# Transformer layer with sliding-window rotary attention, gated feed-forward and spectral mixing

A Trainium2 kernel in raw Bass, and a series of changes to it. Each change is traced through the code, then its result is given.

The kernel computes one transformer layer for eight batches of 512 positions. `batches` makes each engine run the front work of batch 0, then one `body` per batch, then the tail work of batch 7; `body(b, ...)` mixes the attention of b with the front work of b + 1 and the tail work of b - 1, and six of the bodies sit in a loop of three trips. The front normalises `xt`, adds a spectral term and splits queries and keys into three parts that pass through `q_dram` and `k_dram`; the tail does the output projection, the gated feed-forward, a second spectral term in `t_ps` and the store from `x3`. Order between engines comes from semaphores, most of which rise by a fixed amount per batch.

## The inputs

The reference program's inputs, by name, type and shape:

~~~text
L0_attn_x: float32 [8, 512, 128]
L0_attn_wq: float32 [128, 128]
L0_attn_wk: float32 [128, 128]
L0_attn_wv: float32 [128, 128]
L0_attn_wo: float32 [128, 128]
L0_attn_w1: float32 [128, 352]
L0_attn_w2: float32 [352, 128]
L0_attn_w3: float32 [128, 352]
L0_attn_ln1_g: float32 [128]
L0_attn_ln1_b: float32 [128]
L0_attn_ln2_g: float32 [128]
L0_attn_ln2_b: float32 [128]
L0_ffn_theta: float32 [128, 128]
L0_ffn_phi: float32 [128, 128]
L0_ffn_theta_noise: float32 [128, 128]
L0_ffn_phi_noise: float32 [128, 128]
~~~

## The kernel

This version passes the check below. Parts that the changes do not touch are left out, as marked.

~~~python
import math
import concourse.bass as bass
import concourse.mybir as mybir
import numpy as np
from contextlib import ExitStack
FP32 = mybir.dt.float32
BF16 = mybir.dt.bfloat16
ALU = mybir.AluOpType
ACT = mybir.ActivationFunctionType
AX = mybir.AxisListType.X
BATCH, SEQ, DIM = 8, 512, 128
HEADS = 16
HD = DIM // HEADS
HIDDEN = 352
P = 128
TILES = SEQ // P
PAIRS = HEADS // 2
QUADS = HEADS // 4
CHUNKS = [(0, 128), (128, 128), (256, 96)]
EPS = 1e-5
TINY = 1e-19
THETA = 10000.0
SCALE = HD ** -0.5
NEG = -1e30
SLOTS_Q = (0, 0, 0, 1, 1, 2)
SLOTS_K = (0, 1, 2, 0, 1, 0)
SPLIT_ROWS = 16 * len(SLOTS_Q)
SHIFT_ROWS = SPLIT_ROWS + 1
K_DMAS, Q_DMAS = 16 * 3, 16 * 12
A_USES = 7
UNITS = 2 * 4 * QUADS
def build(nc, x, cos_t, sin_t, wq, wk, wv, wo, w1, w2, w3, g1, b1, g2, b2,
          theta, phi, theta_n, phi_n, out):
    ctx = ExitStack()
    with ctx:
        def sb(name, shape, dt=FP32):
            return ctx.enter_context(nc.sbuf_tensor(name, shape, dt))
        def sem(name):
            return ctx.enter_context(nc.semaphore(name))
# ... lines 40 to 109 left out
        s_ps = ctx.enter_context(nc.psum_tensor("s_ps", [P, 3, 512], FP32))
        a_ps = ctx.enter_context(nc.psum_tensor("a_ps", [P, 2, 512], FP32))
        o_ps = ctx.enter_context(nc.psum_tensor("o_ps", [P, 512], FP32))
        f_ps = ctx.enter_context(nc.psum_tensor("f_ps", [P, 512], FP32))
        t_ps = ctx.enter_context(nc.psum_tensor("t_ps", [P, 512], FP32))
# ... lines 115 to 124 left out
        x_mv = sem("x_mv")
        x_negm = sem("x_negm")
        x_lnvar = sem("x_lnvar")
        x_rstd = sem("x_rstd")
# ... lines 129 to 137 left out
        x1_mv = sem("x1_mv")
        x1_negm = sem("x1_negm")
        x1_lnvar = sem("x1_lnvar")
        x1_rstd = sem("x1_rstd")
# ... lines 142 to 156 left out
        k_spilled = sem("k_spilled")
        k_stacked = sem("k_stacked")
        q_stacked = sem("q_stacked")
        max_scores = sem("max_scores")
        max_done = sem("max_done")
# ... lines 162 to 164 left out
        scores = sem("scores")
        exp_done = sem("exp_done")
        masked = sem("masked")
        pv_done = sem("pv_done")
# ... lines 169 to 173 left out
        tail_dve = sem("tail_dve")
        tail_act = sem("tail_act")
        h_stats = sem("h_stats")
        h_mv = sem("h_mv")
# ... lines 178 to 190 left out
        x2_rstd = sem("x2_rstd")
        n3_ready = sem("n3_ready")
        z2_ready = sem("z2_ready")
        lnz2 = sem("lnz2")
        mag2 = sem("mag2")
        x3_ready = sem("x3_ready")
        stored = sem("stored")
        waits_passed = sem("waits_passed")
        q_dram = nc.dram_tensor("q_dram", (3, P, SEQ), BF16).ap()
        k_dram = nc.dram_tensor("k_dram", (PAIRS, 3, 16, SEQ), BF16).ap()
        block = ctx.enter_context(nc.Block())
        N_WEIGHTS = 18
        last = BATCH - 1
        def wait_alone(eng, s, n):
            eng.wait_ge(s, n)
            eng.sem_inc(waits_passed, 1)
        def batches(eng, front, body, tail):
            front(0, 0)
            body(0, 0, True, False)
            with eng.Fori(0, (BATCH - 2) // 2) as pair:
                body(2 * pair + 1, 1, True, True)
                body(2 * pair + 2, 0, True, True)
            body(last, last % 2, False, True)
            tail(last, last % 2)
        @block.sync
        def _(sp):
            for dst, src in (
                (raw[:, 0, :], theta), (raw[:, 1, :], theta_n), (raw[:, 2, :], phi), (raw[:, 3, :], phi_n),
                (wqk[:, 0, :], wq), (wqk[:, 2, :], wk), (wv_sb[:, :], wv), (cos_sb[:, :], cos_t),
                (sin_sb[:, :], sin_t), (wo_sb[:, :], wo), (w1_sb[:, :], w1), (w3_sb[:, :], w3),
                (w2_sb[:, 0:2, :], w2[0:256, :].rearrange("(c p) d -> p c d", p=P)),
                (w2_sb[0:96, 2, :], w2[256:352, :]),
                (gb[:, 0:1], g1), (gb[:, 1:2], b1), (gb[:, 2:3], g2), (gb[:, 3:4], b2),
            ):
                sp.dma_start(dst, src).then_inc(weights_in, 16)
            def front(f, p):
                if not (isinstance(f, int) and f < 2):
                    wait_alone(sp, x1_ready, f - 1)
                sp.dma_start(xt[:, p, :, :], x[f].rearrange("(t p) d -> p t d", p=P)).then_inc(x_in, 16)
                if not (isinstance(f, int) and f < 1):
                    wait_alone(sp, q_stacked, Q_DMAS * f)
                    wait_alone(sp, k_stacked, K_DMAS * f)
                for part, (s, n) in enumerate(((high_ready, 2 * f + 1), (mid_ready, 2 * f + 1), (low_q, f + 1))):
                    sp.wait_ge(s, n)
                    sp.dma_start(q_dram[part], parts[:, 0, part, :]).then_inc(q_spilled, 16)
                wait_alone(sp, q_spilled, 48 * (f + 1))
                if not (isinstance(f, int) and f < 2):
                    sp.wait_ge(pv_done, 16 * (f - 1))
                for j, part in enumerate(SLOTS_Q):
                    for g in range(2):
                        src = q_dram[part].rearrange("(s g d) n -> g d s n", g=2, d=HD)
                        sp.dma_start(qz[16 * j + 8 * g:16 * j + 8 * g + 8, p, :, g, :], src[g]).then_inc(q_stacked, 16)
                for part, (s, n) in enumerate(((high_ready, 2 * f + 2), (mid_ready, 2 * f + 2), (low_k, f + 1))):
                    sp.wait_ge(s, n)
                    sp.dma_start(k_dram[:, part], parts[:, 1, part, :]).then_inc(k_spilled, 16)
                sp.wait_ge(k_spilled, 48 * (f + 1))
                for row, n in ((0, 3), (48, 2), (80, 1)):
                    sp.dma_start(ks[row:row + 16 * n, p, :, :],
                                 k_dram[:, 0:n].rearrange("s a r n -> (a r) s n")).then_inc(k_stacked, 16)
            def body(b, p, has_front, has_tail):
                if has_front:
                    front(b + 1, 1 - p)
                if has_tail:
                    tail(b - 1, 1 - p)
            def tail(w, p):
                wait_alone(sp, x3_ready, w + 1)
                sp.dma_start(out[w].rearrange("(t p) d -> p t d", p=P), x3[:, :, :]).then_inc(stored, 16)
            batches(sp, front, body, tail)
            sp.wait_ge(stored, 16 * BATCH)
        @block.gpsimd
        def _(pool):
            for n, (t, v) in enumerate(((ident, 0.0), (ident_b, 0.0), (band_mask, 0.0), (causal_mask, 0.0))):
                nc.gpsimd.memset(t[:], v).then_inc(consts_made, 1)
            pool.wait_ge(consts_made, 4)
            nc.gpsimd.memset(ks[96:128, :, :, :], 1.0).then_inc(masks_made, 1)
            pool.wait_ge(masks_made, 1)
            for t in (ident, ident_b):
                nc.gpsimd.affine_select(out=t[:, :], in_=t[:, :], compare_op=ALU.not_equal, fill=1.0, base=0,
                                        pattern=[[-1, P]], channel_multiplier=1).then_inc(masks_made, 1)
            nc.gpsimd.affine_select(out=causal_mask[:], in_=causal_mask[:], compare_op=ALU.is_ge, fill=NEG, base=0,
                                    pattern=[[0, 4], [-1, P]], channel_multiplier=1).then_inc(masks_made, 1)
            nc.gpsimd.affine_select(out=band_mask[:], in_=band_mask[:], compare_op=ALU.is_ge, fill=NEG, base=0,
                                    pattern=[[0, 2], [1, 2 * P]], channel_multiplier=-1).then_inc(consts_made, 1)
            pool.wait_ge(consts_made, 5)
            nc.gpsimd.affine_select(out=band_mask[:], in_=band_mask[:], compare_op=ALU.is_ge, fill=NEG, base=P,
                                    pattern=[[0, 2], [-1, 2 * P]], channel_multiplier=1).then_inc(masks_made, 1)
            def norm(dst, src, negm, rs, done):
                for t in range(TILES):
                    ins = nc.gpsimd.tensor_scalar(dst[:, t, :], src[:, t, :], negm[:, t:t + 1], rs[:, t:t + 1],
                                                  ALU.add, ALU.mult)
                ins.then_inc(done, 1)
            def f_n0(f, p):
                pool.wait_ge(x_rstd, f + 1)
                wait_alone(pool, x_negm, f + 1)
                norm(n0, xt[:, p], f_negm[:, 0], f_rs[:, 0], n0_ready)
            def f_yn(f, p):
                pool.wait_ge(rs2_ready, f + 1)
                wait_alone(pool, x1_negm, f + 1)
                norm(yn, x1[:, p], f_negm[:, 1], f_rs[:, 3], yn_ready)
            def f_rope(f, i):
                pool.wait_ge(front_dve, 6 * f + 3 + 2 * i)
                nc.gpsimd.tensor_tensor(roped[:, i, :], rot[:, i, 0, :], rot[:, i, 1, :], ALU.add).then_inc(roped_ready, 1)
            def f_resid_q(f):
                pool.wait_ge(high_ready, 2 * f + 1)
                nc.gpsimd.tensor_tensor(resid[:, 0, :], roped[:, 0, :], parts[:, 0, 0, :], ALU.subtract).then_inc(resid_q, 1)
            def f_low_q(f):
                pool.wait_ge(mid_ready, 2 * f + 1)
                pool.wait_ge(resid_q, f + 1)
                nc.gpsimd.tensor_tensor(parts[:, 0, 2, :], resid[:, 0, :], parts[:, 0, 1, :], ALU.subtract).then_inc(low_q, 1)
            def mask(b, s):
                kt = s % 4
                wait_alone(pool, exp_done, 32 * b + 2 * s + 2)
                own = prob[:, s % 4, :, :, 0:P].rearrange("p a g n -> p (a g) n")
                ins = nc.gpsimd.affine_select(out=own, in_=own, compare_op=ALU.is_ge, fill=0.0, base=0,
                                              pattern=[[0, 4], [1, P]], channel_multiplier=-1)
                if kt < 3:
                    nxt = prob[:, s % 4, :, :, P:2 * P].rearrange("p a g n -> p (a g) n")
                    ins = nc.gpsimd.affine_select(out=nxt, in_=nxt, compare_op=ALU.is_ge, fill=0.0, base=0,
                                                  pattern=[[0, 4], [-1, P]], channel_multiplier=1)
                ins.then_inc(masked, 1)
            def t_n2(w):
                pool.wait_ge(h_rstd, w + 1)
                wait_alone(pool, h_negm, w + 1)
                norm(n2, h, t_negm[:, 0], t_rs[:, 0], n2_ready)
            def t_hx1(w, p):
                pool.wait_ge(tail_dve, 10 * w + 2)
                nc.gpsimd.tensor_tensor(hx1[:, :, :], h[:, :, :], x1[:, p, :, :], ALU.add).then_inc(hx1_ready, 1)
            def t_u(w, c):
                pool.wait_ge(silu_s, 3 * w + c + 1)
                r = CHUNKS[c][1]
                nc.gpsimd.tensor_tensor(act_up[0:r, c % 2, :], up[0:r, c % 2, :], sg[0:r, 2, :], ALU.mult).then_inc(silu_u, 1)
            def t_n3(w):
                pool.wait_ge(x2_rstd, w + 1)
                wait_alone(pool, x2_negm, w + 1)
                norm(n3, x2, t_negm[:, 1], t_rs[:, 1], n3_ready)
            def first(f, p):
                f_n0(f, p)
                f_yn(f, p)
                f_rope(f, 0)
                f_resid_q(f)
                f_low_q(f)
                f_rope(f, 1)
            def body(b, p, has_front, has_tail):
                f, w = b + 1, b - 1
                for s in range(16):
                    if has_front and s == 0:
                        f_n0(f, 1 - p)
                    if has_tail and s == 4:
                        t_hx1(w, 1 - p)
                    if has_front and s == 4:
                        f_yn(f, 1 - p)
                    if has_tail and s in (7, 9, 11):
                        t_u(w, (s - 7) // 2)
                    if has_front and s == 7:
                        f_rope(f, 0)
                    if has_front and s == 8:
                        f_resid_q(f)
                    if has_front and s == 9:
                        f_low_q(f)
                        f_rope(f, 1)
                    if has_tail and s == 4:
                        t_n2(w)
                    if has_tail and s == 13:
                        t_n3(w)
                    mask(b, s)
            def tail(w, p):
                t_hx1(w, p)
                t_n2(w)
                for c in range(3):
                    t_u(w, c)
                t_n3(w)
            batches(pool, first, body, tail)
        @block.scalar
        def _(act):
            act.wait_ge(angles, 6)
            nc.scalar.activation(spec_w[:, 0:P], ang[:, 0, :], ACT.Sin).then_inc(spec_ready, 1)
            nc.scalar.activation(spec_w[:, P:2 * P], ang[:, 1, :], ACT.Sin).then_inc(spec_ready, 1)
            act.preload_act_table_set("natural_log_exp_and_others")
            def rsqrt(dst, tmp, var, lnsem, done, n):
                nc.scalar.activation(tmp, var, ACT.Ln, bias=eps_ap[:, 0:1]).then_inc(lnsem, 1)
                act.wait_ge(lnsem, n)
                nc.scalar.activation(dst, tmp, ACT.Exp, scale=-0.5).then_inc(done, 1)
            def magnitude(dst, tmp, z, lnsem, done, n):
                nc.scalar.activation(tmp, z, ACT.Ln, bias=eps_ap[:, 1:2]).then_inc(lnsem, 1)
                act.wait_ge(lnsem, n)
                nc.scalar.activation(dst, tmp, ACT.Exp, scale=0.5, bias=eps_ap[:, 2:3]).then_inc(done, 1)
            def f_rs0(f):
                act.wait_ge(x_mv, f + 1)
                rsqrt(f_rs[:, 0, :], f_ln[:, 0, :], f_mv[:, 0, :, 1], x_lnvar, x_rstd, f + 1)
            def f_n0T(f):
                act.wait_ge(front_mm, 9 * f + 1)
                nc.scalar.activation(n0T[:, :], f_ps[:, :], ACT.Copy).then_inc(front_act, 1)
            def f_square(f, half):
                act.wait_ge(front_mm, 9 * f + 2 + half)
                nc.scalar.activation(f_sq[:, 2 * half:2 * half + 2, :].rearrange("p t n -> p (t n)"), f_ps[:, :],
                                     ACT.Square).then_inc(front_act, 1)
            def f_mag1(f):
                act.wait_ge(z1_ready, f + 1)
                magnitude(f_mag[:, :, :], f_lz[:, :, :], f_z[:, :, :], lnz1, mag1, f + 1)
            def f_rs1(f):
                act.wait_ge(x1_mv, f + 1)
                rsqrt(f_rs[:, 1, :], f_ln[:, 1, :], f_mv[:, 1, :, 1], x1_lnvar, x1_rstd, f + 1)
            def f_rs2(f):
                act.wait_ge(vy_ready, f + 1)
                rsqrt(f_rs[:, 2, :], f_ln[:, 2, :], f_vyt[:, 1, :], vy_ln, vy_rstd, f + 1)
            def f_high(f, i):
                act.wait_ge(roped_ready, 2 * f + i + 1)
                if not (isinstance(f, int) and f < 1):
                    act.wait_ge(k_spilled if i else q_spilled, 48 * f)
                nc.scalar.activation(parts[:, i, 0, :], roped[:, i, :], ACT.Copy).then_inc(high_ready, 1)
            def f_mid(f, i):
                act.wait_ge(resid_k if i else resid_q, f + 1)
                nc.scalar.activation(parts[:, i, 1, :], resid[:, i, :], ACT.Copy).then_inc(mid_ready, 1)
            def maxT(a, c):
                act.wait_ge(maxT_mm, 4 * a + c + 1)
                if not (isinstance(a, int) and 4 * a + c < 2):
                    act.wait_ge(shift_in, 16 * (4 * a + c - 1))
                nc.scalar.activation(mxT[:, c % 2, :], a_ps[0:16, 1, 0:P], ACT.Copy, scale=-1.0).then_inc(maxT_out, 1)
            def shift(a, p, c):
                act.wait_ge(maxT_out, 4 * a + c + 1)
                dst = qz[SPLIT_ROWS:SHIFT_ROWS, p, 2 * c:2 * c + 2, :, :].rearrange("o s g n -> o (s g n)")
                act.dma_start(dst, mxT[:, c % 2, :]).then_inc(shift_in, 16)
            def exp(b, v):
                kt = (v % 8) // 2
                act.wait_ge(scores, 32 * b + v + 1)
                if not (isinstance(b, int) and 16 * b + v // 2 < 4):
                    act.wait_ge(pv_done, 16 * b + v // 2 - 3)
                n = 2 * P if kt < 3 else P
                bank = s_ps[:, v % 3, 0:2 * n].rearrange("p (g n) -> p g n", g=2)
                nc.scalar.activation(prob[:, (v // 2) % 4, v % 2, :, 0:n], bank, ACT.Exp, scale=SCALE).then_inc(exp_done, 1)
            def o_copy(b, c):
                act.wait_ge(pv_done, 16 * b + 4 * c + 4)
                nc.scalar.activation(o_sb[:, :], o_ps[:, :], ACT.Copy).then_inc(o_out, 1)
            def t_rs0(w):
                act.wait_ge(h_mv, w + 1)
                rsqrt(t_rs[:, 0, :], t_ln[:, 0, :], t_mv[:, 0, :, 1], h_lnvar, h_rstd, w + 1)
            def t_sig(w, c):
                r = CHUNKS[c][1]
                act.wait_ge(tail_dve, 10 * w + 4 + 2 * c)
                nc.scalar.activation(sg[0:r, 0, :], up[0:r, c % 2, :], ACT.Exp, scale=-1.0).then_inc(silu_e, 1)
                act.wait_ge(silu_e, 3 * w + c + 1)
                nc.scalar.activation(sg[0:r, 1, :], sg[0:r, 0, :], ACT.Ln, bias=eps_ap[0:r, 3:4]).then_inc(silu_l, 1)
                act.wait_ge(silu_l, 3 * w + c + 1)
                if c:
                    act.wait_ge(silu_u, 3 * w + c)
                nc.scalar.activation(sg[0:r, 2, :], sg[0:r, 1, :], ACT.Exp, scale=-1.0).then_inc(silu_s, 1)
            def t_rs1(w):
                act.wait_ge(x2_mv, w + 1)
                rsqrt(t_rs[:, 1, :], t_ln[:, 1, :], t_mv[:, 1, :, 1], x2_lnvar, x2_rstd, w + 1)
            def t_n3T(w):
                act.wait_ge(tail_mm, 13 * w + 11)
                nc.scalar.activation(n3T[:, :], t_ps[:, :], ACT.Copy).then_inc(tail_act, 1)
            def t_square(w, half):
                act.wait_ge(tail_mm, 13 * w + 12 + half)
                nc.scalar.activation(t_sq[:, 2 * half:2 * half + 2, :].rearrange("p t n -> p (t n)"), t_ps[:, :],
                                     ACT.Square).then_inc(tail_act, 1)
            def t_mag2(w):
                act.wait_ge(z2_ready, w + 1)
                magnitude(t_mag[:, :, :], t_lz[:, :, :], t_z[:, :, :], lnz2, mag2, w + 1)
            def first(f, p):
                f_rs0(f)
                f_n0T(f)
                f_square(f, 0)
                f_square(f, 1)
                f_mag1(f)
                f_rs1(f)
                f_rs2(f)
                f_high(f, 0)
                f_mid(f, 0)
                f_high(f, 1)
                f_mid(f, 1)
                maxT(f, 0)
                shift(f, p, 0)
# ... lines 464 to 512 left out
            def tail(w, p):
                o_copy(w, 3)
                t_rs0(w)
                for c in range(3):
                    t_sig(w, c)
                t_rs1(w)
                t_n3T(w)
                t_square(w, 0)
                t_square(w, 1)
                t_mag2(w)
            batches(act, first, body, tail)
        @block.vector
        def _(dve):
# ... lines 526 to 553 left out
            def stats(src, st, mv, negm, s_st, s_mv, s_neg, n):
                for t in range(TILES):
                    ins = nc.vector.bn_stats(st[:, t, :], src[:, t, :])
                ins.then_inc(s_st, 1)
                wait_alone(dve, s_st, n)
                for t in range(TILES):
                    ins = nc.vector.bn_aggr(mv[:, t, :], st[:, t, :])
                ins.then_inc(s_mv, 1)
                dve.wait_ge(s_mv, n)
                nc.vector.tensor_scalar(negm, mv[:, :, 0], -1.0, None, ALU.mult).then_inc(s_neg, 1)
            def f_stats0(f, p):
                dve.wait_ge(x_in, 16 * (f + 1))
                stats(xt[:, p], f_st[:, 0], f_mv[:, 0], f_negm[:, 0, :], x_stats, x_mv, x_negm, f + 1)
            def f_x1(f, p):
                dve.wait_ge(front_act, 3 * f + 3)
                nc.vector.tensor_tensor(f_z[:, :, :], f_sq[:, :, 0:P], f_sq[:, :, P:2 * P], ALU.add).then_inc(z1_ready, 1)
            def f_x1b(f, p):
                dve.wait_ge(mag1, f + 1)
                if not (isinstance(f, int) and f < 2):
                    dve.wait_ge(hx1_ready, f - 1)
                nc.vector.tensor_tensor(x1[:, p, :, :], xt[:, p, :, :], f_mag[:, :, :], ALU.add).then_inc(x1_ready, 1)
                dve.wait_ge(x1_ready, f + 1)
                stats(x1[:, p], f_st[:, 1], f_mv[:, 1], f_negm[:, 1, :], x1_stats, x1_mv, x1_negm, f + 1)
            def f_vy(f):
                dve.wait_ge(x1_rstd, f + 1)
                nc.vector.tensor_tensor(f_vyt[:, 0, :], f_mv[:, 1, :, 1], f_rs[:, 1, :], ALU.mult).then_inc(vy_part, 1)
                dve.wait_ge(vy_part, f + 1)
                nc.vector.tensor_tensor(f_vyt[:, 1, :], f_vyt[:, 0, :], f_rs[:, 1, :], ALU.mult).then_inc(vy_ready, 1)
            def f_y(f, p):
                for t in range(TILES):
                    ins = nc.vector.tensor_scalar(y[:, p, t, :], x1[:, p, t, :], f_negm[:, 1, t:t + 1],
                                                  f_rs[:, 1, t:t + 1], ALU.add, ALU.mult)
                ins.then_inc(y_ready, 1)
            def f_rs2(f):
                dve.wait_ge(vy_rstd, f + 1)
                nc.vector.tensor_tensor(f_rs[:, 3, :], f_rs[:, 1, :], f_rs[:, 2, :], ALU.mult).then_inc(rs2_ready, 1)
            def f_n1T(f):
                dve.wait_ge(front_mm, 9 * f + 4)
                nc.vector.tensor_scalar(n1T[:, :], f_ps[:, :], gb[:, 0:1], gb[:, 1:2], ALU.mult, ALU.add).then_inc(front_dve, 1)
            def f_rot(f, i, j):
                dve.wait_ge(front_mm, 9 * f + 5 + 2 * i + j)
                nc.vector.tensor_tensor(rot[:, i, j, :], f_ps[:, :], (sin_sb if j else cos_sb)[:, :], ALU.mult).then_inc(front_dve, 1)
            def f_v(f, p):
                dve.wait_ge(front_mm, 9 * f + 9)
                if not (isinstance(f, int) and f < 2):
                    dve.wait_ge(pv_done, 16 * (f - 1))
                nc.vector.tensor_copy(vaug[:, p, :, :, 0:HD].rearrange("p t h d -> p (t h) d"),
                                      f_ps[:, :].rearrange("p (a d) -> p a d", d=HD)).then_inc(front_dve, 1)
            def f_resid_k(f):
                dve.wait_ge(high_ready, 2 * f + 2)
                nc.vector.tensor_tensor(resid[:, 1, :], roped[:, 1, :], parts[:, 1, 0, :], ALU.subtract).then_inc(resid_k, 1)
            def f_low_k(f):
                dve.wait_ge(mid_ready, 2 * f + 2)
                nc.vector.tensor_tensor(parts[:, 1, 2, :], resid[:, 1, :], parts[:, 1, 1, :], ALU.subtract).then_inc(low_k, 1)
            def amax(a, c, j):
                dve.wait_ge(max_scores, A_USES * (4 * a + c) + j + 1)
                bank = a_ps[:, j % 2, :]
                if j == 0:
                    dst = mx[:, c % 2, :, :, 0]
                    src = bank.rearrange("p (s g n) -> p s g n", s=2, g=2)
                else:
                    t, pr = (j + 1) // 2, (j + 1) % 2
                    dst, src = mx[:, c % 2, pr, :, t], bank.rearrange("p (g n) -> p g n", g=2)
                nc.vector.tensor_reduce(dst, src, AX, ALU.max).then_inc(max_done, 1)
            def o_norm(b, c):
                dve.wait_ge(oT_mm, 4 * b + c + 1)
                oT = o_ps[:, :].rearrange("p (t h n) -> p t h n", t=TILES, h=4)
                nc.vector.reciprocal(rden[:, :, :], oT[:, :, :, HD]).then_inc(den_done, 1)
                dve.wait_ge(den_done, 4 * b + c + 1)
                if c == 0 and not (isinstance(b, int) and b < 1):
                    dve.wait_ge(tail_mm, 13 * (b - 1) + 1)
                for t in range(TILES):
                    dst = attn[:, t, 32 * c:32 * c + 32].rearrange("p (h d) -> p h d", h=4)
                    ins = nc.vector.tensor_tensor(dst, oT[:, t, :, 0:HD],
                                                  rden[:, t, :].unsqueeze(2).to_broadcast([P, 4, HD]), ALU.mult)
                ins.then_inc(attn_done, 1)
            def t_attnT(w):
                dve.wait_ge(tail_mm, 13 * w + 1)
                nc.vector.tensor_copy(attnT[:, :], t_ps[:, :]).then_inc(tail_dve, 1)
            def t_h(w, p):
                dve.wait_ge(tail_mm, 13 * w + 2)
                nc.vector.tensor_tensor(h[:, :, :], t_ps[:, :].rearrange("p (t n) -> p t n", t=TILES),
                                        y[:, p, :, :], ALU.add).then_inc(tail_dve, 1)
                dve.wait_ge(tail_dve, 10 * w + 2)
                stats(h, t_st[:, 0], t_mv[:, 0], t_negm[:, 0, :], h_stats, h_mv, h_negm, w + 1)
            def t_n2T(w):
                dve.wait_ge(tail_mm, 13 * w + 3)
                nc.vector.tensor_scalar(n2T[:, :], t_ps[:, :], gb[:, 2:3], gb[:, 3:4], ALU.mult, ALU.add).then_inc(tail_dve, 1)
            def t_up(w, c):
                r = CHUNKS[c][1]
                dve.wait_ge(tail_mm, 13 * w + 4 + 2 * c)
                nc.vector.tensor_scalar(up[0:r, c % 2, :], t_ps[0:r, :], -43.0, None, ALU.max).then_inc(tail_dve, 1)
            def t_gate(w, c):
                r = CHUNKS[c][1]
                dve.wait_ge(tail_mm, 13 * w + 5 + 2 * c)
                dve.wait_ge(silu_u, 3 * w + c + 1)
                nc.vector.tensor_tensor(gated[0:r, c, :], t_ps[0:r, :], act_up[0:r, c % 2, :], ALU.mult).then_inc(tail_dve, 1)
            def t_x2(w):
                dve.wait_ge(tail_mm, 13 * w + 10)
                dve.wait_ge(hx1_ready, w + 1)
                nc.vector.tensor_tensor(x2[:, :, :], t_ps[:, :].rearrange("p (t n) -> p t n", t=TILES),
                                        hx1[:, :, :], ALU.add).then_inc(tail_dve, 1)
                dve.wait_ge(tail_dve, 10 * w + 10)
                stats(x2, t_st[:, 1], t_mv[:, 1], t_negm[:, 1, :], x2_stats, x2_mv, x2_negm, w + 1)
            def t_z2(w):
                dve.wait_ge(tail_act, 3 * w + 3)
                nc.vector.tensor_tensor(t_z[:, :, :], t_sq[:, :, 0:P], t_sq[:, :, P:2 * P], ALU.add).then_inc(z2_ready, 1)
            def t_x3(w):
                dve.wait_ge(mag2, w + 1)
                if not isinstance(w, int) or w > 0:
                    dve.wait_ge(stored, 16 * w)
                nc.vector.tensor_tensor(x3[:, :, :], x2[:, :, :], t_mag[:, :, :], ALU.add).then_inc(x3_ready, 1)
            def first(f, p):
                f_stats0(f, p)
                f_x1(f, p)
                f_x1b(f, p)
                f_vy(f)
                f_y(f, p)
                f_rs2(f)
                f_n1T(f)
                f_rot(f, 0, 0)
                f_rot(f, 0, 1)
                f_rot(f, 1, 0)
                f_rot(f, 1, 1)
                f_v(f, p)
                f_resid_k(f)
                f_low_k(f)
                for j in range(A_USES):
                    amax(f, 0, j)
            def body(b, p, has_front, has_tail):
                f, w = b + 1, b - 1
                for s in range(16):
                    c, k = divmod(s, 4)
                    use = [[0, 1, 2], [3, 4, 5], [6], []][k]
                    do_max = c < 3 or has_front
                    a = (b, c + 1) if c < 3 else (f, 0)
                    if s == 0 and has_front:
                        f_stats0(f, 1 - p)
                    if do_max:
                        for j in use[0:1]:
                            amax(*a, j)
                    if has_tail:
                        if s == 1:
                            o_norm(w, 3)
                        if s == 2:
                            t_attnT(w)
# ... lines 700 to 737 left out
            def tail(w, p):
                o_norm(w, 3)
                t_attnT(w)
                t_h(w, p)
                t_n2T(w)
                for c in range(3):
                    t_up(w, c)
                    t_gate(w, c)
                t_x2(w)
                t_z2(w)
                t_x3(w)
            batches(dve, first, body, tail)
        @block.tensor
        def _(pe):
# ... lines 752 to 757 left out
            def transposes(dst, src, done):
                for t in range(TILES):
                    ins = nc.tensor.transpose(dst[:, t * P:(t + 1) * P], src[:, t, :], ident[:, :])
                ins.then_inc(done, 1)
            def spectral(dst, srcT, half, done):
                for i in range(2):
                    t = 2 * half + i
                    ins = mm(dst[:, i * 2 * P:(i + 1) * 2 * P], srcT[:, t * P:(t + 1) * P], spec_w[:, :],
                             start=True, stop=True)
                ins.then_inc(done, 1)
            def f_T0(f):
                pe.wait_ge(n0_ready, f + 1)
                if not (isinstance(f, int) and f < 1):
                    pe.wait_ge(front_dve, 6 * f)
                transposes(f_ps, n0, front_mm)
            def f_spec(f, half):
                pe.wait_ge(front_act, 3 * f + 1 + half)
                spectral(f_ps, n0T, half, front_mm)
            def f_T1(f):
                pe.wait_ge(yn_ready, f + 1)
                pe.wait_ge(front_act, 3 * f + 3)
                transposes(f_ps, yn, front_mm)
            def f_proj(f, i):
                pe.wait_ge(front_dve, 6 * f + 1 + i)
                mm(f_ps[:, :], wqk[:, i, :], n1T[:, :], start=True, stop=True).then_inc(front_mm, 1)
            def f_v(f):
                pe.wait_ge(front_dve, 6 * f + 5)
                for t in range(TILES):
                    ins = mm(f_ps[:, t * P:(t + 1) * P], n1T[:, t * P:(t + 1) * P], wv_sb[:, :], start=True, stop=True)
                ins.then_inc(front_mm, 1)
            def amax(a, p, c, j):
                quad = 4 * a + c
                if c == 0 and j == 0:
                    pe.wait_ge(k_stacked, K_DMAS * (a + 1))
                    pe.wait_ge(q_stacked, Q_DMAS * (a + 1))
                first_ever = isinstance(a, int) and a == 0 and c == 0
                if j >= 2 or (j == 0 and not first_ever):
                    pe.wait_ge(max_done, A_USES * quad + max(j - 1, 0))
                if j == 1 and not first_ever:
                    pe.wait_ge(maxT_out, quad)
                bank = a_ps[:, j % 2, :]
# ... lines 799 to 808 left out
                        ins = mm(bank[:, g * 2 * P:(g + 1) * 2 * P], qz[0:SPLIT_ROWS, p, pr, g, t * P:(t + 1) * P],
                                 ks[0:SPLIT_ROWS, p, pr, (t - 1) * P:(t + 1) * P], start=False, stop=True,
                                 skip_group_check=True)
                ins.then_inc(max_scores, 1)
            def maxT(a, c):
                pe.wait_ge(max_done, A_USES * (4 * a + c + 1))
                nc.tensor.transpose(a_ps[0:16, 1, 0:P], mx[:, c % 2, :, :, :].rearrange("p s g t -> p (s g t)"),
                                    ident[:, :]).then_inc(maxT_mm, 1)
            def score(b, p, v):
                c, kt, pr = v // 8, (v % 8) // 2, 2 * (v // 8) + v % 2
                if v % 8 == 0:
                    pe.wait_ge(shift_in, 16 * (4 * b + c + 1))
                if not (isinstance(b, int) and 32 * b + v < 3):
                    pe.wait_ge(exp_done, 32 * b + (v - 2 if v > 1 else v - 1))
                n = 2 * P if kt < 3 else P
                mm(s_ps[:, v % 3, 0:2 * n], ks[0:SHIFT_ROWS, p, pr, kt * P:(kt + 1) * P],
                   qz[0:SHIFT_ROWS, p, pr, :, kt * P:kt * P + n], start=True, stop=True).then_inc(scores, 1)
            def pv(b, p, s):
                c, kt = divmod(s, 4)
                pe.wait_ge(masked, 16 * b + s + 1)
                if kt == 0 and not (isinstance(b, int) and 4 * b + c < 1):
                    pe.wait_ge(attn_done, 4 * b + c)
                n = 2 * P if kt < 3 else P
                for hh in range(4):
                    ins = mm(o_ps[32 * hh:32 * hh + 32, kt * P:kt * P + n], vaug[:, p, kt, 4 * c + hh, :],
                             prob[:, s % 4, hh // 2, hh % 2, 0:n], start=(kt == 0), stop=(kt == 3),
                             skip_group_check=True)
                ins.then_inc(pv_done, 1)
            def oT(b, c):
                pe.wait_ge(o_out, 4 * b + c + 1)
                for t in range(TILES):
                    ins = nc.tensor.transpose(o_ps[:, t * P:(t + 1) * P], o_sb[:, t * P:(t + 1) * P], ident[:, :])
                ins.then_inc(oT_mm, 1)
            def t_attn(w):
                pe.wait_ge(attn_done, 4 * w + 4)
                if not isinstance(w, int) or w > 0:
                    pe.wait_ge(tail_act, 3 * w)
                transposes(t_ps, attn, tail_mm)
            def t_wo(w):
                pe.wait_ge(tail_dve, 10 * w + 1)
                for t in range(TILES):
                    ins = mm(t_ps[:, t * P:(t + 1) * P], attnT[:, t * P:(t + 1) * P], wo_sb[:, :], start=True, stop=True)
                ins.then_inc(tail_mm, 1)
            def t_n2(w):
                pe.wait_ge(n2_ready, w + 1)
                pe.wait_ge(tail_dve, 10 * w + 2)
                transposes(t_ps, n2, tail_mm)
            def t_ffn(w, i):
                at, r = CHUNKS[i // 2]
                pe.wait_ge(tail_dve, 10 * w + 3 + i)
                mm(t_ps[0:r, :], (w3_sb if i % 2 else w1_sb)[:, at:at + r], n2T[:, :], start=True, stop=True).then_inc(tail_mm, 1)
            def t_w2(w):
                pe.wait_ge(tail_dve, 10 * w + 9)
                for t in range(TILES):
                    for c, (_, r) in enumerate(CHUNKS):
                        ins = mm(t_ps[:, t * P:(t + 1) * P], gated[0:r, c, t * P:(t + 1) * P], w2_sb[0:r, c, :],
                                 start=(c == 0), stop=(c == 2))
                ins.then_inc(tail_mm, 1)
            def t_n3(w):
                pe.wait_ge(n3_ready, w + 1)
                pe.wait_ge(tail_dve, 10 * w + 10)
                transposes(t_ps, n3, tail_mm)
            def t_spec(w, half):
                pe.wait_ge(tail_act, 3 * w + 1 + half)
                spectral(t_ps, n3T, half, tail_mm)
            def first(f, p):
                f_T0(f)
                f_spec(f, 0)
                f_spec(f, 1)
                f_T1(f)
                for i in range(4):
                    f_proj(f, i)
                f_v(f)
                for j in range(A_USES):
                    amax(f, p, 0, j)
                maxT(f, 0)
            def body(b, p, has_front, has_tail):
                f, w = b + 1, b - 1
                for s in range(16):
                    c, k = divmod(s, 4)
                    use = [[0, 1, 2], [3, 4, 5], [6], []][k]
                    do_max = c < 3 or has_front
                    a = (b, p, c + 1) if c < 3 else (f, 1 - p, 0)
                    score(b, p, 2 * s)
                    if do_max:
                        for j in use[0:1]:
                            amax(*a, j)
                    if s == 0 and has_tail:
                        pv(w, 1 - p, 15)
                    if s == 1 and has_tail:
                        oT(w, 3)
                    if s in (5, 9, 13):
                        oT(b, s // 4 - 1)
                    if has_tail:
                        if s == 2:
                            t_attn(w)
                        if s == 3:
                            t_wo(w)
                        if s == 5:
                            t_n2(w)
                        if 6 <= s <= 11:
                            t_ffn(w, s - 6)
# ... lines 911 to 940 left out
            def tail(w, p):
                pv(w, p, 15)
                oT(w, 3)
                t_attn(w)
                t_wo(w)
                t_n2(w)
                for i in range(6):
                    t_ffn(w, i)
                t_w2(w)
                t_n3(w)
                t_spec(w, 0)
                t_spec(w, 1)
            batches(pe, first, body, tail)
_INS = ['L0_attn_x', 'L0_attn_wq', 'L0_attn_wk', 'L0_attn_wv', 'L0_attn_wo', 'L0_attn_w1', 'L0_attn_w2', 'L0_attn_w3',
        'L0_attn_ln1_g', 'L0_attn_ln1_b', 'L0_attn_ln2_g', 'L0_attn_ln2_b', 'L0_ffn_theta', 'L0_ffn_phi',
        'L0_ffn_theta_noise', 'L0_ffn_phi_noise']
def rope_tables():
    freqs = (1.0 / np.float32(THETA) ** (np.arange(0, HD, 2, dtype=np.float32) / np.float32(HD))).astype(np.float32)
    angle = np.outer(freqs, np.arange(SEQ, dtype=np.float32)).astype(np.float32)
    rows = np.tile(np.repeat(angle, 2, axis=0), (HEADS, 1))
    return np.cos(rows).astype(np.float32), np.sin(rows).astype(np.float32)
def kernel(**inputs):
# ... lines 963 to 966 left out
    def give(name, a):
        arrays[name] = a
        aps[name] = nc.dram_tensor(name, a.shape, mybir.dt.from_np(a.dtype), kind="ExternalInput").ap()
# ... lines 970 to 975 left out
    out = nc.dram_tensor("out", (BATCH, SEQ, DIM), FP32, kind="ExternalOutput").ap()
# ... lines 977 to 982 left out
~~~

## The check

Each version is built for the chip and then run in the instruction-level simulator with its race detector on. The run must end, and the outputs must be finite and agree with the reference within bounds. A version can fail by a data race (a PSUM bank conflict among them), a semaphore race, a deadlock, NaN or inf, wrong values, a read of memory that it has not written, or a refusal by the build. The simulator fills memory that was never written with NaN and refuses most reads of bytes that still belong to an earlier tile.

## Change 1, to the kernel above

~~~diff
--- before.py
+++ after.py
@@ -223,6 +223,7 @@
                 (gb[:, 0:1], g1), (gb[:, 1:2], b1), (gb[:, 2:3], g2), (gb[:, 3:4], b2),
             ):
                 sp.dma_start(dst, src).then_inc(weights_in, 16)
+            sp.sem_inc(stored, 16)
             def front(f, p):
                 if not (isinstance(f, int) and f < 2):
                     wait_alone(sp, x1_ready, f - 1)
@@ -256,7 +257,7 @@
                 wait_alone(sp, x3_ready, w + 1)
                 sp.dma_start(out[w].rearrange("(t p) d -> p t d", p=P), x3[:, :, :]).then_inc(stored, 16)
             batches(sp, front, body, tail)
-            sp.wait_ge(stored, 16 * BATCH)
+            sp.wait_ge(stored, 16 * BATCH + 16)
         @block.gpsimd
         def _(pool):
             for n, (t, v) in enumerate(((ident, 0.0), (ident_b, 0.0), (band_mask, 0.0), (causal_mask, 0.0))):
@@ -362,6 +363,7 @@
             batches(pool, first, body, tail)
         @block.scalar
         def _(act):
+            act.sem_inc(tail_act, 3)
             act.wait_ge(angles, 6)
             nc.scalar.activation(spec_w[:, 0:P], ang[:, 0, :], ACT.Sin).then_inc(spec_ready, 1)
             nc.scalar.activation(spec_w[:, P:2 * P], ang[:, 1, :], ACT.Sin).then_inc(spec_ready, 1)
@@ -656,12 +658,11 @@
                 dve.wait_ge(tail_dve, 10 * w + 10)
                 stats(x2, t_st[:, 1], t_mv[:, 1], t_negm[:, 1, :], x2_stats, x2_mv, x2_negm, w + 1)
             def t_z2(w):
-                dve.wait_ge(tail_act, 3 * w + 3)
+                dve.wait_ge(tail_act, 3 * w + 6)
                 nc.vector.tensor_tensor(t_z[:, :, :], t_sq[:, :, 0:P], t_sq[:, :, P:2 * P], ALU.add).then_inc(z2_ready, 1)
             def t_x3(w):
                 dve.wait_ge(mag2, w + 1)
-                if not isinstance(w, int) or w > 0:
-                    dve.wait_ge(stored, 16 * w)
+                dve.wait_ge(stored, 16 * w + 16)
                 nc.vector.tensor_tensor(x3[:, :, :], x2[:, :, :], t_mag[:, :, :], ALU.add).then_inc(x3_ready, 1)
             def first(f, p):
                 f_stats0(f, p)
@@ -869,7 +870,7 @@
                 pe.wait_ge(tail_dve, 10 * w + 10)
                 transposes(t_ps, n3, tail_mm)
             def t_spec(w, half):
-                pe.wait_ge(tail_act, 3 * w + 1 + half)
+                pe.wait_ge(tail_act, 3 * w + 4 + half)
                 spectral(t_ps, n3T, half, tail_mm)
             def first(f, p):
                 f_T0(f)
~~~

The change adds 16 to `stored` and 3 to `tail_act` before any batch work, and raises the waits in `t_z2`, `t_x3`, `t_spec` and the final store wait to match. Two things are to be checked: whether `t_attn`, still waiting for `3 * w`, writes `t_ps` only after `t_square` of the previous batch has read it, and whether `t_x3` overwrites `x3` only after the previous store completes.

ACT adds to `tail_act` three times a batch, in `t_n3T` and two `t_square` calls. With the initial 3, the count `3 * w` stands for batches up to w - 2, so this wait alone does not cover the second `t_square` of batch w - 1. The wait `pe.wait_ge(attn_done, 4 * w + 4)` does. It needs `o_norm(w, 3)`, which DVE runs one body after batch w's own, or in `tail`. The `t_z2` of batch w - 1 belongs to batch w's own body (`f, w = b + 1, b - 1`), earlier on DVE's in-order queue. It waits for 3(w - 1) + 6 = 3w + 3, which means every `t_square` of batch w - 1 is done.

`stored` holds 16 plus 16 per store. Store w needs `x3_ready` at w + 1, so `16 * w + 16` in `t_x3` requires all w earlier stores complete. `t_spec` at `3 * w + 4 + half` needs one, then two, steps of its own batch. The final 144 needs all eight stores.

Verdict: it passes the check.

Result: the version passed the check.

## Change 2, to the kernel above

~~~diff
--- before.py
+++ after.py
@@ -362,6 +362,7 @@
             batches(pool, first, body, tail)
         @block.scalar
         def _(act):
+            act.sem_inc(tail_act, 3)
             act.wait_ge(angles, 6)
             nc.scalar.activation(spec_w[:, 0:P], ang[:, 0, :], ACT.Sin).then_inc(spec_ready, 1)
             nc.scalar.activation(spec_w[:, P:2 * P], ang[:, 1, :], ACT.Sin).then_inc(spec_ready, 1)
~~~

The change makes the scalar engine add 3 to `tail_act` before its first wait and leaves every wait on that semaphore as printed. Two things are to be checked: whether `t_spec(w, 0)` reads `n3T` and overwrites `t_ps` only after `t_n3T` of the same batch has finished, and whether `t_z2` reads `t_sq` only after both `t_square` calls of that batch.

`t_spec` waits for `3 * w + 1 + half`, meant as three steps per earlier batch plus `t_n3T` and then `t_square(w, 0)`. For batch 0 the thresholds are 1 and 2, while `act.sem_inc(tail_act, 3)` has already set 3. So `t_spec(0, 0)` is held neither for `n3T` nor for ACT's read of `t_ps`. It still stands behind `t_n3(0)` on PE, which waits for `n3_ready`; DVE's `stats` of `x2`, ACT's `rsqrt` and Pool's `norm` must run first.

`t_z2` has one wait, `dve.wait_ge(tail_act, 3 * w + 3)`. For batch 0 it asks for 3, which is there from the start. The first data in `t_sq` comes from `t_square(0, 0)`, which waits for `tail_mm` at 12, beyond `t_n3(0)` and `t_spec(0, 0)`. DVE starts this chain in `t_x2`, and nothing in the chain holds DVE back. Its add reads `t_sq` with neither half written, ahead of the fault in `t_spec`, which lies further down the chain.

Verdict: it reads memory that it has not written, or goes out of bounds.

Result: the version read memory that it had not written, or went out of bounds.

~~~text
RuntimeError: Attempt to read data for sbuf tensor t_sq (id: 71) accessed memory that's uninitialized
~~~

## Change 3, on top of change 1

~~~diff
--- before.py
+++ after.py
@@ -842,8 +842,7 @@
                 ins.then_inc(oT_mm, 1)
             def t_attn(w):
                 pe.wait_ge(attn_done, 4 * w + 4)
-                if not isinstance(w, int) or w > 0:
-                    pe.wait_ge(tail_act, 3 * w)
+                pe.wait_ge(tail_act, 3 * w + 3)
                 transposes(t_ps, attn, tail_mm)
             def t_wo(w):
                 pe.wait_ge(tail_dve, 10 * w + 1)
~~~

The change replaces the conditional wait for `3 * w` on `tail_act` in `t_attn` with an unconditional wait for `3 * w + 3`. Two things are to be checked: whether the count `3 * w + 3` means that both `t_square` calls of the previous batch have read `t_ps`, and whether for batch 0 that count is reached without any work that itself depends on `t_attn`.

`tail_act` starts at 3 and gains three steps a batch on ACT: `t_n3T`, `t_square(w, 0)`, `t_square(w, 1)`. The count `3 * w + 3` is therefore the initial 3 plus all steps of batches 0 to w - 1. The last of these steps is added when the second `t_square` of batch w - 1 completes, and that is the final reader of `t_ps` in its batch. `transposes(t_ps, attn, tail_mm)` is issued after the wait, so it overwrites nothing still to be read.

That last step needs `tail_mm` at 13w, which PE supplies with the second `t_spec` of batch w - 1. That call is tail work of the earlier batch, ahead of `t_attn(w)` on PE, and takes nothing from it. For w = 0 the threshold is 3. It is supplied by `act.sem_inc(tail_act, 3)`, which stands before ACT's first wait, `act.wait_ge(angles, 6)`, and so depends on no other engine. No circle of waits passes through `t_attn`.

Verdict: it passes the check.

Result: the version passed the check.
